# Image tokens through attention, then a top-one routed expert feed-forward

A Trainium2 kernel in raw Bass, and a series of changes to it. Each change is traced through the code, then its result is given.

The kernel normalises and embeds 128 images of 169 tokens each, applies attention over pairs of images, and scatters each token's row into `kept.by_expert` under its chosen expert. `plan` then pads each expert's region to whole slots of 256 rows and writes `table`: per slot the expert number and the first row, and for the first 83 slots a packed word of expert numbers. `experts` runs the 92 slots as a software pipeline whose stages sit on different engines at fixed lags: Sync loads rows, VectorE normalises and takes low halves, ScalarE takes high halves and the GELU, TensorE does transposes and both matmuls, and Pool scatters results. `steps` peels the first `PEEL` steps, loops eight steps per round, and unrolls the tail up to `SLOTS + LAST`. Every handover between engines inside `experts` is an explicit semaphore count, and `pay`, `o`, `gh`, `gl`, `g` and the PSUM banks are reused as rings guarded by those counts.

## The inputs

The reference program's inputs, by name, type and shape:

~~~text
x: float32 [128, 2, 104, 104]
L0_tok_gamma: float32 [10, 104, 104]
L0_tok_beta: float32 [10, 104, 104]
L0_tok_W: float32 [128, 10, 8, 8]
L0_tok_b: float32 [128]
L0_attn_Wq: float32 [128, 128]
L0_attn_Wv: float32 [128, 128]
L0_attn_Wk: float32 [128, 128]
L0_ffn_Ws: float32 [128, 8]
L0_ffn_bs: float32 [8]
L0_ffn_W1: float32 [8, 128, 512]
L0_ffn_b1: float32 [8, 512]
L0_ffn_W2: float32 [8, 512, 128]
L0_ffn_b2: float32 [8, 128]
~~~

## The kernel

This version passes the check below. Parts that the changes do not touch are left out, as marked.

~~~python
from contextlib import ExitStack
import numpy as np
import concourse.bass as bass
from concourse import mybir
F32 = mybir.dt.float32
BF16 = mybir.dt.bfloat16
F16 = mybir.dt.float16
I32 = mybir.dt.int32
ALU = mybir.AluOpType
ACT = mybir.ActivationFunctionType
AX = mybir.AxisListType
IMAGES = 128
D = 128
GRID = 13
TOKENS = GRID * GRID
ALL = IMAGES * TOKENS
VARIANTS = 5
PIXELS = 10 * 104 * 104
TOK_EPS = 1e-7
LN_EPS = 1e-5
GROUP_AT = [0, 4, 7, 10]
GROUP_N = [4, 3, 3, 3]
GROUPS = len(GROUP_AT)
ROW_UNROLL = 4
PARTS = 12
CHUNKS = [(0, 3), (3, 6), (6, 9), (9, 12), (12, 13)]
RUNS = [(0, 0, 1), (0, 1, 3), (1, 3, 6), (2, 6, 9), (3, 9, 12), (4, 12, 13)]
PE_CHUNK = 3
PAIRS = IMAGES // 2
HEAD = 105
TAIL = TOKENS - HEAD
PAIR = 2 * TOKENS
EXPERTS = 8
F = 512
FC = F // 128
SLOT = 256
REGION = ALL + SLOT
DUMMY = EXPERTS * REGION
SLOTS = (ALL + EXPERTS * (SLOT - 1)) // SLOT
PAY = D + 4
NOBODY = 1 << 20
SLOT_UNROLL = 8
RUN = SLOT_UNROLL + 2
WORDS = SLOTS - RUN + 1
OUT_RING = 4
W_SCALE = 64.0
MASKED = -30000.0
SCORE_SCALE = 0.25 / float(np.sqrt(np.float32(D)))
C_ID, C_UP, C_TRI, C_TRIT, C_MULT = 0, 128, 256, 384, 448
C_DESC, C_RUN0, C_ID0, C_HALF, C_SLOT = 457, 465, 473, 476, 478
C_END = C_SLOT + SLOTS
def constants():
    c = np.zeros((128, C_END), np.float32)
    k = np.arange(128)
    c[:, C_ID:C_ID + 128] = np.eye(128)
    c[:, C_UP:C_UP + 128] = k[:, None] < k[None, :]
    c[:, C_TRI:C_TRI + 128] = np.where(k[:, None] < k[None, :], 0.0, MASKED)
    c[:, C_TRIT:C_TRIT + 64] = np.where(k[:, None] % 64 < k[None, :64], 0.0, MASKED)
    r, s = k // 64, k // 32 % 2
    for a in range(3):
# ... lines 61 to 73 left out
    return c
def own_wait(eng, sem, value, passed):
    if not isinstance(value, int):
        value = eng.to_reg(value)
    eng.wait_ge(passed, 1)
    eng.wait_ge(sem, value)
class Kept:
    def __init__(self, nc):
        def sb(name, shape, dt=F32):
            return nc.alloc_sbuf_tensor(name, shape, dt)
        def dram(name, shape, dt=F32):
            return nc.dram_tensor(name, shape, dt, kind="Internal").ap()
        self.banks = [nc.alloc_psum_tensor(f"bank{i}", [128, 512], F32) for i in range(8)]
# ... lines 87 to 98 left out
    def col(self, at, n=1):
        return self.const[:, at:at + n]
class TokenizerRows:
    def __init__(self, nc, ctx, kept, a):
        self.xa = ctx.enter_context(nc.sbuf_tensor("x_aligned", [128, 2, GRID * IMAGES], F32))
        self.xo = ctx.enter_context(nc.sbuf_tensor("x_offset", [128, 4, (GRID + 1) * IMAGES], F32))
        self.gbr = ctx.enter_context(nc.sbuf_tensor("parts_row", [PARTS, 2, GRID * D], BF16))
        self.s_xa = [nc.alloc_semaphore(f"x_aligned_loaded{i}") for i in range(2)]
        self.s_xo = [nc.alloc_semaphore(f"x_offset_loaded{i}") for i in range(4)]
        self.s_gb = [nc.alloc_semaphore(f"parts_row_loaded{i}") for i in range(2)]
        self.xa_d = a["x_al"].rearrange("p r c b -> p (r c b)")
        self.xo_d = a["x_off"].rearrange("p r c b -> p (r c b)")
        self.gb_d = kept.gb
    def load_xa(self, eng, row, n):
        w = GRID * IMAGES
        eng.dma_start(self.xa[:, n % 2, :], self.xa_d[:, bass.ds(row * w, w)]).then_inc(self.s_xa[n % 2], 16)
    def load_parts(self, eng, row, n):
        w = GRID * D
        eng.dma_start(self.gbr[:, n % 2, :], self.gb_d[:, bass.ds(row * w, w)]).then_inc(self.s_gb[n % 2], 16)
    def load_xo(self, eng, row, n):
        w = (GRID + 1) * IMAGES
        eng.dma_start(self.xo[:, n % 4, :], self.xo_d[:, bass.ds(row * w, w)]).then_inc(self.s_xo[n % 4], 16)
def image_statistics(nc, kept, hnT, tok, rows_in, a):
    with ExitStack() as ctx:
        def sb(name, shape, dt=F32):
            return ctx.enter_context(nc.sbuf_tensor("stats_" + name, shape, dt))
        def sem(name):
            return nc.alloc_semaphore("stats_" + name)
        ROW = GRID * IMAGES
# ... lines 128 to 130 left out
        X_RUNS = [run for run in RUNS if run[0] < PE_CHUNK]
# ... lines 132 to 154 left out
        T_AT, T_N = [0, 128], [128, TOKENS - 128]
# ... lines 156 to 158 left out
        with nc.Block() as block:
# ... lines 160 to 188 left out
            @block.gpsimd
            def _(pool):
                nc.gpsimd.memset(mhalf[:, :], -0.5).then_inc(s_half, 1)
                pool.wait_ge(s_half, 1)
                pool.wait_ge(s_stp, 4)
                nc.gpsimd.tensor_tensor(tok["rstd"][:, :], s12[:, 5:6], mhalf[:, :], ALU.pow).then_inc(s_pow, 1)
            @block.scalar
            def _(act):
                for c, (lo, hi) in enumerate(CHUNKS):
                    act.wait_ge(s_x[c], 16)
                    if c >= 2:
                        act.wait_ge(s_sqred, sum(run[0] <= c - 2 for run in RUNS))
                        act.wait_ge(s_ssq, c - 1)
                    nc.scalar.activation(squares(c), x[:, lo:hi, :, :], ACT.Square).then_inc(s_sq, 1)
                act.wait_ge(s_inner, 1)
                nc.scalar.activation(inner[:, :], inner_ps[0:1, :], ACT.Copy).then_inc(s_inner_sb, 1)
            @block.vector
            def _(dve):
# ... lines 207 to 211 left out
                def link(ins):
                    nonlocal steps
                    steps += 1
                    ins.then_inc(s_ch, 1)
                    dve.wait_ge(s_ch, steps)
                for j in range(2):
                    n = T_N[j]
# ... lines 219 to 331 left out
def tokenizer(nc, kept, hnT, tok, rows_in):
    with ExitStack() as ctx:
        def sb(name, shape, dt=F32):
            return ctx.enter_context(nc.sbuf_tensor("tok_" + name, shape, dt))
        def sem(name):
            return nc.alloc_semaphore("tok_" + name)
# ... lines 338 to 354 left out
        RD = GRID * D
        def rows(eng, row):
            row(0, 0)
            with eng.Fori(0, (GRID - 1) // ROW_UNROLL) as i:
                for j in range(1, ROW_UNROLL + 1):
                    row(i, j)
        def lagged(i, j, g, lag):
            n = GROUPS * j + g - lag
            return None if n < 0 else (i, n // GROUPS, n % GROUPS)
        def drained(step, lag):
            i, j = (GRID - 1) // ROW_UNROLL - 1, ROW_UNROLL
            for n in range(lag):
                step(*lagged(i, j + 1, n, lag))
        def weights_free(eng, i, j, pj):
            before = GRID if pj == GRID - 1 else 4 if pj < 3 else 3
            if GRID * j + pj - before >= 0:
                eng.wait_ge(s_tok, GRID * (ROW_UNROLL * i + j) + pj - before + 1)
        def slot(pj):
            return 3 if pj == GRID - 1 else pj % 3
        with nc.Block() as block:
            @block.sync
            def _(sp):
                def store(pi, j):
                    sp.wait_ge(s_h, GROUPS * (pi + 1))
                    sp.dma_start(kept.h[:, bass.ds(pi * RD, RD)],
                                 hrow[:, j % 2, :, :].rearrange("p t d -> p (t d)")).then_inc(s_hst[j % 2], 16)
                def refill(i, j, last):
                    pi = ROW_UNROLL * i + j
                    sp.wait_ge(s_tok, GRID * pi)
                    if not last or pi + 1 < GRID:
                        rows_in.load_xa(sp, pi + 1, j + 1)
                        rows_in.load_parts(sp, pi + 1, j + 1)
                    if not last or pi + 3 < GRID + 1:
                        rows_in.load_xo(sp, pi + 3, j + 3)
                    store(pi - 1, j - 1)
                with sp.Fori(0, 2) as i:
                    for j in range(1, ROW_UNROLL + 1):
                        refill(i, j, False)
                for j in range(1, ROW_UNROLL + 1):
                    refill(2, j, True)
                store(GRID - 1, 0)
                sp.wait_ge(s_hst[0], 16 * 7)
                sp.wait_ge(s_hst[1], 16 * 6)
# ... lines 398 to 449 left out
                def normalise(i, j, g):
                    q = GROUPS * (ROW_UNROLL * i + j) + g
                    dve.wait_ge(s_rs, q + 1)
                    if GROUPS * j + g >= 2:
                        dve.wait_ge(s_tp, q - 1)
                    for n in range(GROUP_N[g]):
                        pj = GROUP_AT[g] + n
                        last = nc.vector.tensor_scalar(hn[:, g % 2, n, :], hrow[:, j % 2, pj, :],
                                                       mv[:, j % 2, pj, 0:1], rs[:, j % 2, pj:pj + 1],
                                                       ALU.subtract, ALU.mult)
                    last.then_inc(s_hn, 1)
# ... lines 461 to 482 left out
            @block.gpsimd
            def _(pool):
                pool.wait_ge(s_mh, 2)
                def row(i, j):
                    for g in range(GROUPS):
                        q = GROUPS * (ROW_UNROLL * i + j) + g
                        pj, n = GROUP_AT[g], GROUP_N[g]
                        pool.wait_ge(s_mv, q + 1)
                        if GROUPS * j + g > 0:
                            pool.wait_ge(s_rs, q)
                        nc.gpsimd.tensor_tensor(ve[:, 0:n], mv[:, j % 2, pj:pj + n, 1], eps[:, 0:n], ALU.add)\
                            .then_inc(s_ve, 1)
                        pool.wait_ge(s_ve, q + 1)
                        nc.gpsimd.tensor_tensor(rs[:, j % 2, pj:pj + n], ve[:, 0:n], mhalf[:, 0:n], ALU.pow)\
                            .then_inc(s_rs, 1)
                rows(pool, row)
            @block.tensor
            def _(pe):
                def transposes(i, j, g):
                    q = GROUPS * (ROW_UNROLL * i + j) + g
                    pe.wait_ge(s_hn, q + 1)
                    if GROUPS * j + g >= 2:
                        pe.wait_ge(s_hnT, q - 1)
                    for n in range(GROUP_N[g]):
                        last = nc.tensor.transpose(tp[g % 2][:, n * D:(n + 1) * D], hn[:, g % 2, n, :],
                                                   kept.col(C_ID, 128))
                    last.then_inc(s_tp, 1)
# ... lines 510 to 541 left out
def attention(nc, kept, hnT, ffn, a):
    with ExitStack() as ctx:
        def sb(name, shape, dt=F32):
            return ctx.enter_context(nc.sbuf_tensor("attn_" + name, shape, dt))
        def sem(name):
            return nc.alloc_semaphore("attn_" + name)
        RING = 4
# ... lines 549 to 577 left out
        N = [HEAD, HEAD, 128]
# ... lines 579 to 589 left out
        INITS = 19
        CHOICE, PLACE = 6, 5
        LAST = 5
        PEEL, UNROLL = 7, RING
        LOOPS = (PAIRS - PEEL) // UNROLL
        W_PARTS = FC
        W1_STEP, W2_STEP = 2, PAIRS - UNROLL * LOOPS
        def w_part(j, live):
            for w, first, here in ((0, W1_STEP, True), (1, W2_STEP, not live(0))):
                if here and first <= j < first + W_PARTS:
                    c, n = j - first, EXPERTS * D
                    hi, lo = (ffn[name][c][:, :] for name in (("w2_hi", "w2_lo") if w else ("w1_hi", "w1_lo")))
                    return w_ffn[:, c * n:(c + 1) * n], hi, lo, W_PARTS * w + c + 1
        def steps(eng, step):
            for n in range(PEEL):
                step(0, n, lambda lag, n=n: n >= lag)
            with eng.Fori(0, LOOPS) as i:
                for j in range(PEEL, PEEL + UNROLL):
                    step(i, j, lambda lag: True)
            for n in range(PEEL + UNROLL * LOOPS, PAIRS + LAST):
                step(LOOPS, n - UNROLL * LOOPS, lambda lag, n=n: n - lag < PAIRS)
        with nc.Block() as block:
            @block.sync
            def _(sp):
                def load(i, j):
                    p = RING * i + j
                    if j >= 2:
                        sp.wait_ge(s_h2, p - 1)
                    h = kept.h
                    sp.dma_start(hin[0:HEAD, j % 2, 0:2, :], h[bass.ds(2 * p, 2), 0:HEAD * D]
                                 .rearrange("b (t e) -> t b e", e=D)).then_inc(s_hin[j % 2], 16)
                    for k in range(2):
                        sp.dma_start(hin[TAIL * k:TAIL * (k + 1), j % 2, 2, :], h[bass.ds(2 * p + k, 1), HEAD * D:]
                                     .rearrange("b (t e) -> (b t) e", e=D)).then_inc(s_hin[j % 2], 16)
                def step(i, j, live):
                    if live(0):
                        load(i, j)
                    if j == 0:
                        sp.dma_start(b2[:, 0, :], a["b2"].broadcast_to([96, EXPERTS * D])).then_inc(s_b2, 16)
                    if j == 1:
                        sp.dma_start(w_ffn[:, :], a["w1"]).then_inc(s_w_ffn, 16)
                    if j == PEEL - 1:
                        sp.wait_ge(s_w_lo, W_PARTS)
                        sp.dma_start(w_ffn[:, :], a["w2"]).then_inc(s_w_ffn, 16)
                steps(sp, step)
            @block.gpsimd
            def _(pool):
                pool.wait_ge(s_init, INITS)
                last_row = pool.to_reg(DUMMY - 1)
                def rstd(i, j):
                    p = RING * i + j
                    pool.wait_ge(s_mv, p + 1)
                    o = pay[:, j % RING, :, :]
                    if j >= 1:
                        pool.wait_ge(s_rs, p)
                    nc.gpsimd.tensor_tensor(ve[:, :], o[:, :, D + 1], eps[:, :], ALU.add).then_inc(s_pool, 1)
                    if j >= RING:
                        number = o[:, :, D + 3].bitcast(I32)
                        nc.gpsimd.tensor_tensor(number, number, ring_tokens[:, :], ALU.add)
                    pool.wait_ge(s_pool, p + 1)
                    nc.gpsimd.tensor_tensor(o[:, :, D + 1], ve[:, :], mhalf[:, :], ALU.pow).then_inc(s_rs, 1)
                def scatter(i, j):
                    p = RING * i + j
                    own_wait(pool, s_placed, p + 1, s_init)
                    for k in range(3):
                        n = N[k]
                        nc.gpsimd.indirect_dma_start(
                            out=kept.by_expert[:, :],
                            out_offset=bass.IndirectOffsetOnAxis(ap=idx[0:n, j % RING, k:k + 1], axis=0),
                            in_=pay[0:n, j % RING, k, :], in_offset=None,
                            bounds_check=last_row, oob_is_err=False).then_inc(s_sc[j % RING], 16)
                def step(i, j, live):
                    if live(3):
                        rstd(i, j - 3)
                    if live(5):
                        scatter(i, j - 5)
                steps(pool, step)
                for scattered in s_sc:
                    pool.wait_ge(scattered, 48 * (PAIRS // RING))
            @block.scalar
            def _(act):
# ... lines 671 to 699 left out
                def normalise(i, j):
                    p = RING * i + j
                    act.wait_ge(s_shift, p + 1)
                    if j >= 2:
                        act.wait_ge(s_tps, p - 1)
                    for k in range(3):
                        n = N[k]
                        last = nc.scalar.activation(xn[0:n, j % 2, k, :], pay[0:n, j % RING, k, 0:D], ACT.Identity,
                                                    bias=shift[0:n, k:k + 1],
                                                    scale=pay[0:n, j % RING, k, D + 1:D + 2])
                    last.then_inc(s_xn, 1)
# ... lines 711 to 717 left out
                def exp_logits(i, j):
                    p = RING * i + j
                    act.wait_ge(s_choice, CHOICE * p + 3)
                    nc.scalar.activation(ex[:, j % 2, :, :], d[:, :, :], ACT.Exp).then_inc(s_ex, 1)
                def step(i, j, live):
                    if live(4):
                        copy_xT(i, j - 4)
                    if live(0):
                        copy_x(i, j)
                    if live(1):
                        tanh_qk(i, j - 1)
                    if live(3):
                        normalise(i, j - 3)
                    if live(4):
                        exp_logits(i, j - 4)
                    if live(1):
                        tanh_v(i, j - 1)
                        exp_scores(i, j - 1)
                    if (part := w_part(j, live)) is not None:
                        whole, hi, lo, parts = part
                        act.wait_ge(s_w_ffn, 16 if parts <= W_PARTS else 32)
                        nc.scalar.activation(hi, whole, ACT.Copy, scale=W_SCALE).then_inc(s_w_hi, 1)
                steps(act, step)
            @block.vector
            def _(dve):
# ... lines 743 to 792 left out
                def shifts(i, j):
# ... lines 794 to 798 left out
                    nc.vector.scalar_tensor_tensor(out=shift[:, :], in0=o[:, :, D], scalar=-1.0, in1=o[:, :, D + 1],
                                                   op0=ALU.mult, op1=ALU.mult).then_inc(s_shift, 1)
                def over_tiles(t):
                    return t[:, :].unsqueeze(1).broadcast_to([128, 3, EXPERTS])
                def over_experts(t):
                    return t[:, :].unsqueeze(2).broadcast_to([128, 3, EXPERTS])
                def place(i, j):
# ... lines 806 to 810 left out
                    if j >= 1:
                        dve.wait_ge(s_placed, p)
                    nc.vector.tensor_tensor(rr[:, :, :], rk, over_tiles(run), ALU.add).then_inc(s_place, 1)
                    dve.wait_ge(s_ex, p + 1)
                    nc.vector.tensor_reduce(se[:, 0, :], ex[:, j % 2, :, :], AX.X, ALU.add).then_inc(s_place, 1)
                    dve.wait_ge(s_place, done + 1)
                    nc.vector.tensor_tensor(rro[:, :, :], rr[:, :, :], oh[:, j % 2, :, :], ALU.mult)\
                        .then_inc(s_place, 1)
                    dve.wait_ge(s_place, done + 2)
                    nc.vector.tensor_scalar(se[:, 1, :], se[:, 0, :], W_SCALE, None, ALU.mult).then_inc(s_place, 1)
                    dve.wait_ge(s_place, done + 3)
                    nc.vector.tensor_reduce(pos[:, :], rro[:, :, :], AX.X, ALU.add).then_inc(s_place, 1)
                    nc.vector.tensor_tensor(run_next[:, :], run[:, :], rk_ps[:, 24:32], ALU.add)
                    dve.wait_ge(s_place, done + 4)
                    nc.vector.reciprocal(pay[:, j % RING, :, D + 2], se[:, 1, :])
                    dve.wait_ge(s_place, done + 5)
                    nc.vector.tensor_copy(idx[:, j % RING, :], pos[:, :]).then_inc(s_placed, 1)
                def step(i, j, live):
                    choosing, attended = live(4), live(2)
                    c, b = j - 4, j - 2
# ... lines 831 to 838 left out
                    if choosing:
                        dve.wait_ge(s_lg, RING * i + c + 1)
                        nc.vector.tensor_tensor(lb[:, :, :], lg, over_tiles(kept.b_s), ALU.add).then_inc(s_choice, 1)
                        dve.wait_ge(s_choice, chosen + 1)
                        nc.vector.tensor_reduce(m[:, :], lb[:, :, :], AX.X, ALU.max).then_inc(s_choice, 1)
# ... lines 844 to 851 left out
                    if attended:
                        dve.wait_ge(s_ops, RING * i + b + 1)
                        nc.vector.tensor_scalar(den[:, 0, :], o[:, :, D], 1e-30, None, ALU.max).then_inc(s_den, 1)
                    if choosing:
                        dve.wait_ge(s_choice, chosen + 3)
                        nc.vector.scalar_tensor_tensor(out=w[:, :, :], in0=d[:, :, :], scalar=0.0, in1=desc,
                                                       op0=ALU.is_equal, op1=ALU.mult).then_inc(s_choice, 1)
                    if attended:
                        dve.wait_ge(s_den, den_steps + 1)
# ... lines 861 to 896 left out
            def _(pe):
# ... lines 898 to 951 left out
                def transposes(i, j):
                    p = RING * i + j
                    pe.wait_ge(s_xn, p + 1)
                    if j >= 1:
                        pe.wait_ge(s_xT, p)
                    for k in range(3):
                        n = N[k]
                        last = nc.tensor.transpose(t_ps[:, k * D:k * D + n], xn[0:n, j % 2, k, :],
                                                   kept.const[0:n, C_ID:C_ID + n])
                    last.then_inc(s_tps, 1)
# ... lines 962 to 970 left out
                def ranks(i, j):
# ... lines 972 to 984 left out
                    last.then_inc(s_rk, 1)
                def step(i, j, live):
                    if live(1):
                        queries_keys(i, j - 1)
                    if live(4):
                        logits(i, j - 4)
                    if live(2):
                        attend(i, j - 2)
                    if live(1):
                        values(i, j - 1)
                        scores(i, j - 1)
                    if live(3):
                        transposes(i, j - 3)
                    if live(4):
                        ranks(i, j - 4)
                steps(pe, step)
def plan(nc, kept, table):
    with ExitStack() as ctx:
        def sb(name, shape, dt=F32):
            return ctx.enter_context(nc.sbuf_tensor("plan_" + name, shape, dt))
        def sem(name):
            return nc.alloc_semaphore("plan_" + name)
        run_i = sb("run_i", [1, EXPERTS], I32)
        n_i = sb("slots_i", [1, 2, EXPERTS], I32)
        f = sb("expert_rows", [1, 8, EXPERTS])
        le = sb("expert_order", [1, EXPERTS, EXPERTS])
        nle = sb("slots_before", [1, EXPERTS, EXPERTS])
        ge = sb("slot_past_expert", [1, SLOTS, EXPERTS])
        gd = sb("slot_jumps", [1, SLOTS, EXPERTS])
        sl = sb("slot_rows", [1, 8, SLOTS])
        wi = sb("words_i", [1, 3, WORDS], I32)
        pad = sb("padding", [128, 2, PAY])
        s_pad, s_p, s_fill = sem("padding_set"), sem("plan_step"), sem("padding_stored")
        with nc.Block() as block:
            @block.sync
            def _(sp):
                sp.wait_ge(s_pad, 2)
                rows = kept.by_expert
                sp.dma_start(rows[DUMMY:DUMMY + SLOT, :].rearrange("(p k) c -> p k c", k=2), pad[:, :, :])\
                    .then_inc(s_fill, 16)
                sp.wait_ge(s_p, 1)
                for x in range(EXPERTS):
                    at = sp.value_load(run_i[0:1, x:x + 1], min_val=0, max_val=DUMMY - SLOT)
                    sp.dma_start(rows[bass.ds(at, SLOT), :].rearrange("(p k) c -> p k c", k=2), pad[:, :, :])\
                        .then_inc(s_fill, 16)
                sp.wait_ge(s_fill, 16 * (EXPERTS + 1))
            @block.vector
            def _(dve):
                nc.vector.memset(pad[:, :, 0:D + 3], 0.0).then_inc(s_pad, 1)
                nc.vector.memset(pad[:, :, D + 3:PAY].bitcast(I32), NOBODY).then_inc(s_pad, 1)
                count = 0
                def link(ins):
                    nonlocal count
                    count += 1
                    ins.then_inc(s_p, 1)
                    dve.wait_ge(s_p, count)
# ... lines 1041 to 1053 left out
                link(nc.vector.tensor_tensor(nle[:, :, :], le[:, :, :], f[:, 2, :].unsqueeze(1).broadcast_to(sq),
                                             ALU.mult))
                link(nc.vector.tensor_reduce(f[:, 3, :], nle[:, :, :], AX.X, ALU.add))
                link(nc.vector.tensor_scalar(f[:, 4, :], f[:, 2, :], -float(SLOT), float(REGION), ALU.mult, ALU.add))
                se = [1, SLOTS, EXPERTS]
                s = c[0:1, C_SLOT:C_SLOT + SLOTS]
                link(nc.vector.tensor_tensor(ge[:, :, :], f[:, 3, :].unsqueeze(1).broadcast_to(se),
                                             s.unsqueeze(2).broadcast_to(se), ALU.is_le))
                link(nc.vector.tensor_reduce(sl[:, 0, :], ge[:, :, :], AX.X, ALU.add))
                link(nc.vector.tensor_scalar(sl[:, 1, :], sl[:, 0, :], float(EXPERTS - 1), None, ALU.min))
                link(nc.vector.tensor_copy(table[:, 0, :], sl[:, 1, :]))
                for n, (to, of) in ((1, (5, 1)), (2, (6, 5)), (4, (7, 6))):
                    width = SLOTS + 1 - 2 * n
                    link(nc.vector.scalar_tensor_tensor(out=sl[:, to, 0:width], in0=sl[:, of, n:n + width],
                                                        scalar=float(EXPERTS ** n), in1=sl[:, of, 0:width],
                                                        op0=ALU.mult, op1=ALU.add))
                link(nc.vector.tensor_copy(wi[:, 0, :], sl[:, 7, 0:WORDS]))
                link(nc.vector.tensor_copy(wi[:, 1, :], sl[:, 5, RUN - 2:RUN - 2 + WORDS]))
                link(nc.vector.tensor_scalar(wi[:, 2, :], wi[:, 1, :], 3 * (RUN - 2), None, ALU.logical_shift_left))
                link(nc.vector.tensor_tensor(table[:, 2, 0:WORDS], wi[:, 0, :], wi[:, 2, :], ALU.bitwise_or))
                link(nc.vector.tensor_tensor(gd[:, :, :], ge[:, :, :], f[:, 4, :].unsqueeze(1).broadcast_to(se),
                                             ALU.mult))
                link(nc.vector.tensor_reduce(sl[:, 2, :], gd[:, :, :], AX.X, ALU.add))
                link(nc.vector.scalar_tensor_tensor(out=sl[:, 3, :], in0=s, scalar=float(SLOT), in1=sl[:, 2, :],
                                                    op0=ALU.mult, op1=ALU.add))
                link(nc.vector.tensor_scalar(sl[:, 4, :], sl[:, 3, :], float(DUMMY), None, ALU.min))
                link(nc.vector.tensor_copy(table[:, 1, :], sl[:, 4, :]))
def experts(nc, kept, table, ffn, out):
    with ExitStack() as ctx:
        def sb(name, shape, dt=F32):
            return ctx.enter_context(nc.sbuf_tensor("ffn_" + name, shape, dt))
        def sem(name):
            return nc.alloc_semaphore("ffn_" + name)
# ... lines 1087 to 1091 left out
        HALVES = 4
        gh = sb("gelu_hi", [128, HALVES, FC, SLOT], F16)
        gl = sb("gelu_lo", [128, HALVES, FC, SLOT], F16)
        o = sb("out_rows", [128, OUT_RING, 2, D])
        up_ps = [kept.banks[0:2], kept.banks[2:4]]
        down_ps, t_ps = kept.banks[4:6], kept.banks[6:8]
        s_in = [sem(f"rows_loaded{i}") for i in range(SLOT_UNROLL)]
        s_xn, s_t, s_hi, s_lo = sem("x_n"), sem("x_t_ps"), sem("x_hi"), sem("x_lo")
        s_up, s_g, s_ghi, s_glo = sem("up_ps"), sem("gelu"), sem("gelu_hi"), sem("gelu_lo")
        s_down, s_o = sem("down_ps"), sem("out_rows")
        s_st = [sem(f"stored{i}") for i in range(OUT_RING)]
        LAST = 4
        PEEL = OUT_RING + LAST
        LOOPS = (SLOTS - PEEL) // SLOT_UNROLL
        def steps(eng, step, round_begins=lambda i: None):
            for n in range(PEEL):
                step(0, n, lambda lag, n=n: n >= lag)
            with eng.Fori(0, LOOPS) as i:
                round_begins(i)
                for j in range(PEEL, PEEL + SLOT_UNROLL):
                    step(i, j, lambda lag: True)
            for n in range(PEEL + SLOT_UNROLL * LOOPS, SLOTS + LAST):
                step(LOOPS, n - SLOT_UNROLL * LOOPS, lambda lag, n=n: n - lag < SLOTS)
        def stores(i, j):
            return SLOT_UNROLL // OUT_RING * i + j // OUT_RING + 1
        def expert(eng, s):
            return eng.value_load(table[0:1, 0, bass.ds(s, 1)], min_val=0, max_val=EXPERTS - 1)
        with nc.Block() as block:
            @block.sync
            def _(sp):
                def load(i, j):
                    s = SLOT_UNROLL * i + j
                    at = sp.value_load(table[0:1, 1, bass.ds(s, 1)], min_val=0, max_val=DUMMY)
                    if j >= SLOT_UNROLL:
                        sp.wait_ge(s_st[j % OUT_RING], 32 * stores(i, j - SLOT_UNROLL))
                    sp.dma_start(pay[:, j % SLOT_UNROLL, :, :], kept.by_expert[bass.ds(at, SLOT), :]
                                 .rearrange("(k p) c -> p k c", k=2)).then_inc(s_in[j % SLOT_UNROLL], 16)
                for j in range(SLOT_UNROLL):
                    load(0, j)
                with sp.Fori(0, SLOTS // SLOT_UNROLL - 1) as i:
                    for j in range(SLOT_UNROLL, 2 * SLOT_UNROLL):
                        load(i, j)
                for j in range(SLOT_UNROLL, SLOT_UNROLL + SLOTS % SLOT_UNROLL):
                    load(SLOTS // SLOT_UNROLL - 1, j)
            @block.gpsimd
            def _(pool):
                last_row = pool.to_reg(ALL - 1)
                def store(i, j):
                    s = SLOT_UNROLL * i + j
                    own_wait(pool, s_o, s + 1, s_xn)
                    for k in range(2):
                        nc.gpsimd.indirect_dma_start(
                            out=out[:, :], out_offset=bass.IndirectOffsetOnAxis(
                                ap=pay[:, j % SLOT_UNROLL, k, D + 3:D + 4].bitcast(I32), axis=0),
                            in_=o[:, j % OUT_RING, k, :], in_offset=None,
                            bounds_check=last_row, oob_is_err=False).then_inc(s_st[j % OUT_RING], 16)
                steps(pool, lambda i, j, live: live(4) and store(i, j - 4))
                for s in range(SLOTS - OUT_RING, SLOTS):
                    pool.wait_ge(s_st[s % OUT_RING], 32 * stores(0, s))
            @block.scalar
            def _(act):
                nc.scalar.preload_act_table(ACT.Gelu)
                def high(i, j):
                    s = SLOT_UNROLL * i + j
                    act.wait_ge(s_t, s + 1)
                    if j >= 2:
                        act.wait_ge(s_up, 2 * (s - 1))
                    nc.scalar.activation(xh[:, j % 2, :], t_ps[j % 2][:, 0:SLOT], ACT.Copy).then_inc(s_hi, 1)
                def gelu(i, j):
                    s = SLOT_UNROLL * i + j
                    x = expert(act, s)
                    if j >= 2:
                        act.wait_ge(s_glo, s - 1)
                    for c in range(FC):
                        if c % 2 == 0:
                            act.wait_ge(s_up, 2 * s + c // 2 + 1)
                        last = nc.scalar.activation(g[:, j % 2, c, :],
                                                    up_ps[j % 2][c // 2][:, c % 2 * SLOT:(c % 2 + 1) * SLOT],
                                                    ACT.Gelu, bias=kept.b1[:, bass.ds(x * FC + c, 1)],
                                                    scale=1.0 / W_SCALE)
                    last.then_inc(s_g, 1)
                def gelu_high(i, j):
                    s = SLOT_UNROLL * i + j
                    act.wait_ge(s_g, s + 1)
                    if j >= HALVES:
                        act.wait_ge(s_down, s - HALVES + 1)
                    nc.scalar.activation(gh[:, j % HALVES, :, :], g[:, j % 2, :, :], ACT.Copy).then_inc(s_ghi, 1)
                def step(i, j, live):
                    if live(1):
                        high(i, j - 1)
                    if live(3):
                        gelu_high(i, j - 3)
                    if live(2):
                        gelu(i, j - 2)
                steps(act, step)
            @block.vector
            def _(dve):
                def normalise(i, j):
                    s = SLOT_UNROLL * i + j
                    dve.wait_ge(s_in[j % SLOT_UNROLL], 16 * (i + j // SLOT_UNROLL + 1))
                    if j >= 2:
                        dve.wait_ge(s_t, s - 1)
                    p = pay[:, j % SLOT_UNROLL, :, :]
                    for k in range(2):
                        last = nc.vector.tensor_scalar(xn[:, j % 2, k, :], p[:, k, 0:D], p[:, k, D:D + 1],
                                                       p[:, k, D + 1:D + 2], ALU.subtract, ALU.mult)
                    last.then_inc(s_xn, 1)
                def low(i, j):
                    s = SLOT_UNROLL * i + j
                    dve.wait_ge(s_hi, s + 1)
                    if j >= 2:
                        dve.wait_ge(s_up, 2 * (s - 1))
                    nc.vector.tensor_tensor(xl[:, j % 2, :], t_ps[j % 2][:, 0:SLOT], xh[:, j % 2, :], ALU.subtract)\
                        .then_inc(s_lo, 1)
                def gelu_low(i, j):
                    s = SLOT_UNROLL * i + j
                    dve.wait_ge(s_ghi, s + 1)
                    if j >= HALVES:
                        dve.wait_ge(s_down, s - HALVES + 1)
                    nc.vector.tensor_tensor(gl[:, j % HALVES, :, :], g[:, j % 2, :, :], gh[:, j % HALVES, :, :],
                                            ALU.subtract)\
                        .then_inc(s_glo, 1)
                def finish(i, j):
                    s = SLOT_UNROLL * i + j
                    dve.wait_ge(s_down, s + 1)
                    if j >= OUT_RING:
                        dve.wait_ge(s_st[j % OUT_RING], 32 * stores(i, j - OUT_RING))
                    p = pay[:, j % SLOT_UNROLL, :, :]
                    for k in range(2):
                        last = nc.vector.scalar_tensor_tensor(out=o[:, j % OUT_RING, k, :], in0=down_ps[j % 2][:, k * D:(k + 1) * D],
                                                              scalar=p[:, k, D + 2:D + 3], in1=p[:, k, 0:D],
                                                              op0=ALU.mult, op1=ALU.add)
                    last.then_inc(s_o, 1)
                def step(i, j, live):
                    if live(0):
                        normalise(i, j)
                    if live(1):
                        low(i, j - 1)
                    if live(3):
                        gelu_low(i, j - 3)
                    if live(4):
                        finish(i, j - 4)
                steps(dve, step)
            @block.tensor
            def _(pe):
                def transposes(i, j):
                    s = SLOT_UNROLL * i + j
                    pe.wait_ge(s_xn, s + 1)
                    if j >= 2:
                        pe.wait_ge(s_lo, s - 1)
                    for k in range(2):
                        last = nc.tensor.transpose(t_ps[j % 2][:, k * D:(k + 1) * D], xn[:, j % 2, k, :],
                                                   kept.col(C_ID, 128))
                    last.then_inc(s_t, 1)
                def up(i, j, x):
                    s = SLOT_UNROLL * i + j
                    pe.wait_ge(s_lo, s + 1)
                    if j >= 2:
                        pe.wait_ge(s_g, s - 1)
                    for c in range(FC):
                        u = up_ps[j % 2][c // 2][:, c % 2 * SLOT:(c % 2 + 1) * SLOT]
                        hi, lo = (ffn[n][c][:, bass.ds(x * D, D)] for n in ("w1_hi", "w1_lo"))
                        nc.tensor.matmul(u, hi, xh[:, j % 2, :], start=True, stop=False)
                        nc.tensor.matmul(u, hi, xl[:, j % 2, :], start=False, stop=False)
                        last = nc.tensor.matmul(u, lo, xh[:, j % 2, :], start=False, stop=True)
                        if c % 2 == 1:
                            last.then_inc(s_up, 1)
                def down(i, j, x):
                    s = SLOT_UNROLL * i + j
                    pe.wait_ge(s_glo, s + 1)
                    if j >= 2:
                        pe.wait_ge(s_o, s - 1)
                    o = down_ps[j % 2][:, 0:2 * D].rearrange("p (k e) -> p k e", k=2)
                    nc.tensor.matmul(o, kept.share[:, :], kept.b2[:, bass.ds(x * D, D)].unsqueeze(1)
                                     .broadcast_to([96, 2, D]), start=True, stop=False)
                    for k in range(2):
                        for c in range(FC):
                            ghi, glo = (t[:, j % HALVES, c, k * 128:(k + 1) * 128] for t in (gh, gl))
                            whi, wlo = (ffn[n][c][:, bass.ds(x * D, D)] for n in ("w2_hi", "w2_lo"))
                            nc.tensor.matmul(o[:, k, :], ghi, whi, start=False, stop=False)
                            nc.tensor.matmul(o[:, k, :], ghi, wlo, start=False, stop=False)
                            last = nc.tensor.matmul(o[:, k, :], glo, whi, start=False,
                                                    stop=k == 1 and c == FC - 1)
                    last.then_inc(s_down, 1)
                word = None
                def load_word(i):
                    nonlocal word
                    word = pe.value_load(table[0:1, 2, bass.ds(SLOT_UNROLL * i + PEEL - 4, 1)], min_val=0,
                                         max_val=EXPERTS ** RUN - 1)
                def expert_of(i, j):
                    if isinstance(i, int):
                        return expert(pe, SLOT_UNROLL * i + j)
                    return (word >> 3 * (j - PEEL + 4)) & (EXPERTS - 1)
                def step(i, j, live):
                    if live(1):
                        transposes(i, j - 1)
                    if live(2):
                        up(i, j - 2, expert_of(i, j - 2))
                    if live(4):
                        down(i, j - 4, expert_of(i, j - 4))
                steps(pe, step, load_word)
def build(nc, out, **a):
    kept = Kept(nc)
    with nc.sbuf_tensor("hnT", [128, ALL], F32) as hnT:
        with ExitStack() as ctx:
            def sb(name, shape, dt=F32):
                return ctx.enter_context(nc.sbuf_tensor(name, shape, dt))
            tok = {"w": sb("w_tok_sb", [128, VARIANTS, D]), "gamma": sb("gamma_sb", [128, TOKENS, VARIANTS]),
                   "rstd": sb("rstd_image", [128, 1]), "stT": sb("image_parts_T", [PARTS, IMAGES], BF16)}
            rows_in = TokenizerRows(nc, ctx, kept, a)
            image_statistics(nc, kept, hnT, tok, rows_in, a)
            tokenizer(nc, kept, hnT, tok, rows_in)
        with nc.sbuf_tensor("slot_table", [1, 3, SLOTS], I32) as table, ExitStack() as ctx:
            ffn = {n: [ctx.enter_context(nc.sbuf_tensor(f"{n}{c}", [128, EXPERTS * D], F16)) for c in range(FC)]
                   for n in ("w1_hi", "w1_lo", "w2_hi", "w2_lo")}
            attention(nc, kept, hnT, ffn, a)
            plan(nc, kept, table)
            experts(nc, kept, table, ffn, out)
def kernel(x, L0_tok_gamma, L0_tok_beta, L0_tok_W, L0_tok_b, L0_attn_Wq, L0_attn_Wv, L0_attn_Wk,
           L0_ffn_Ws, L0_ffn_bs, L0_ffn_W1, L0_ffn_b1, L0_ffn_W2, L0_ffn_b2):
    import concourse.bacc as bacc
    from concourse.bass_utils import run_bass_kernel_spmd
    def patches(p, g):
# ... lines 1315 to 1339 left out
    aps = {n: nc.dram_tensor(n, v.shape, F32, kind="ExternalInput").ap() for n, v in arrays.items()}
    out = nc.dram_tensor("out", (ALL, D), F32, kind="ExternalOutput").ap()
# ... lines 1342 to 1345 left out
~~~

## The check

Each version is built for the chip and then run in the instruction-level simulator with its race detector on. The run must end, and the outputs must be finite and agree with the reference within bounds. A version can fail by a data race (a PSUM bank conflict among them), a semaphore race, a deadlock, NaN or inf, wrong values, a read of memory that it has not written, or a refusal by the build. The simulator fills memory that was never written with NaN and refuses most reads of bytes that still belong to an earlier tile.

## Change 1, to the kernel above

~~~diff
--- before.py
+++ after.py
@@ -40,8 +40,7 @@
 PAY = D + 4
 NOBODY = 1 << 20
 SLOT_UNROLL = 8
-RUN = SLOT_UNROLL + 2
-WORDS = SLOTS - RUN + 1
+WORDS = SLOTS - SLOT_UNROLL + 1
 OUT_RING = 4
 W_SCALE = 64.0
 MASKED = -30000.0
@@ -1011,8 +1010,7 @@
         nle = sb("slots_before", [1, EXPERTS, EXPERTS])
         ge = sb("slot_past_expert", [1, SLOTS, EXPERTS])
         gd = sb("slot_jumps", [1, SLOTS, EXPERTS])
-        sl = sb("slot_rows", [1, 8, SLOTS])
-        wi = sb("words_i", [1, 3, WORDS], I32)
+        sl = sb("slot_rows", [1, 7, SLOTS])
         pad = sb("padding", [128, 2, PAY])
         s_pad, s_p, s_fill = sem("padding_set"), sem("plan_step"), sem("padding_stored")
         with nc.Block() as block:
@@ -1062,15 +1060,11 @@
                 link(nc.vector.tensor_reduce(sl[:, 0, :], ge[:, :, :], AX.X, ALU.add))
                 link(nc.vector.tensor_scalar(sl[:, 1, :], sl[:, 0, :], float(EXPERTS - 1), None, ALU.min))
                 link(nc.vector.tensor_copy(table[:, 0, :], sl[:, 1, :]))
-                for n, (to, of) in ((1, (5, 1)), (2, (6, 5)), (4, (7, 6))):
-                    width = SLOTS + 1 - 2 * n
-                    link(nc.vector.scalar_tensor_tensor(out=sl[:, to, 0:width], in0=sl[:, of, n:n + width],
-                                                        scalar=float(EXPERTS ** n), in1=sl[:, of, 0:width],
+                for n, (to, of) in ((1, (5, 1)), (2, (6, 5)), (4, (5, 6))):
+                    link(nc.vector.scalar_tensor_tensor(out=sl[:, to, 0:SLOTS - n], in0=sl[:, of, n:SLOTS],
+                                                        scalar=float(EXPERTS ** n), in1=sl[:, of, 0:SLOTS - n],
                                                         op0=ALU.mult, op1=ALU.add))
-                link(nc.vector.tensor_copy(wi[:, 0, :], sl[:, 7, 0:WORDS]))
-                link(nc.vector.tensor_copy(wi[:, 1, :], sl[:, 5, RUN - 2:RUN - 2 + WORDS]))
-                link(nc.vector.tensor_scalar(wi[:, 2, :], wi[:, 1, :], 3 * (RUN - 2), None, ALU.logical_shift_left))
-                link(nc.vector.tensor_tensor(table[:, 2, 0:WORDS], wi[:, 0, :], wi[:, 2, :], ALU.bitwise_or))
+                link(nc.vector.tensor_copy(table[:, 2, 0:WORDS], sl[:, 5, 0:WORDS]))
                 link(nc.vector.tensor_tensor(gd[:, :, :], ge[:, :, :], f[:, 4, :].unsqueeze(1).broadcast_to(se),
                                              ALU.mult))
                 link(nc.vector.tensor_reduce(sl[:, 2, :], gd[:, :, :], AX.X, ALU.add))
@@ -1100,7 +1094,7 @@
         s_up, s_g, s_ghi, s_glo = sem("up_ps"), sem("gelu"), sem("gelu_hi"), sem("gelu_lo")
         s_down, s_o = sem("down_ps"), sem("out_rows")
         s_st = [sem(f"stored{i}") for i in range(OUT_RING)]
-        LAST = 4
+        LAST = 5
         PEEL = OUT_RING + LAST
         LOOPS = (SLOTS - PEEL) // SLOT_UNROLL
         def steps(eng, step, round_begins=lambda i: None):
@@ -1145,7 +1139,7 @@
                                 ap=pay[:, j % SLOT_UNROLL, k, D + 3:D + 4].bitcast(I32), axis=0),
                             in_=o[:, j % OUT_RING, k, :], in_offset=None,
                             bounds_check=last_row, oob_is_err=False).then_inc(s_st[j % OUT_RING], 16)
-                steps(pool, lambda i, j, live: live(4) and store(i, j - 4))
+                steps(pool, lambda i, j, live: live(5) and store(i, j - 5))
                 for s in range(SLOTS - OUT_RING, SLOTS):
                     pool.wait_ge(s_st[s % OUT_RING], 32 * stores(0, s))
             @block.scalar
@@ -1177,10 +1171,10 @@
                         act.wait_ge(s_down, s - HALVES + 1)
                     nc.scalar.activation(gh[:, j % HALVES, :, :], g[:, j % 2, :, :], ACT.Copy).then_inc(s_ghi, 1)
                 def step(i, j, live):
+                    if live(3):
+                        gelu_high(i, j - 3)
                     if live(1):
                         high(i, j - 1)
-                    if live(3):
-                        gelu_high(i, j - 3)
                     if live(2):
                         gelu(i, j - 2)
                 steps(act, step)
@@ -1223,14 +1217,14 @@
                                                               op0=ALU.mult, op1=ALU.add)
                     last.then_inc(s_o, 1)
                 def step(i, j, live):
+                    if live(5):
+                        finish(i, j - 5)
+                    if live(3):
+                        gelu_low(i, j - 3)
+                    if live(1):
+                        low(i, j - 1)
                     if live(0):
                         normalise(i, j)
-                    if live(1):
-                        low(i, j - 1)
-                    if live(3):
-                        gelu_low(i, j - 3)
-                    if live(4):
-                        finish(i, j - 4)
                 steps(dve, step)
             @block.tensor
             def _(pe):
@@ -1273,23 +1267,23 @@
                             last = nc.tensor.matmul(o[:, k, :], glo, whi, start=False,
                                                     stop=k == 1 and c == FC - 1)
                     last.then_inc(s_down, 1)
-                word = None
-                def load_word(i):
-                    nonlocal word
-                    word = pe.value_load(table[0:1, 2, bass.ds(SLOT_UNROLL * i + PEEL - 4, 1)], min_val=0,
-                                         max_val=EXPERTS ** RUN - 1)
-                def expert_of(i, j):
+                words = {}
+                def load_words(i):
+                    for lag in (2, 5):
+                        words[lag] = pe.value_load(table[0:1, 2, bass.ds(SLOT_UNROLL * i + PEEL - lag, 1)], min_val=0,
+                                                   max_val=EXPERTS ** SLOT_UNROLL - 1)
+                def expert_of(i, j, lag):
                     if isinstance(i, int):
-                        return expert(pe, SLOT_UNROLL * i + j)
-                    return (word >> 3 * (j - PEEL + 4)) & (EXPERTS - 1)
+                        return expert(pe, SLOT_UNROLL * i + j - lag)
+                    return (words[lag] >> 3 * (j - PEEL)) & (EXPERTS - 1)
                 def step(i, j, live):
+                    if live(5):
+                        down(i, j - 5, expert_of(i, j, 5))
                     if live(1):
                         transposes(i, j - 1)
                     if live(2):
-                        up(i, j - 2, expert_of(i, j - 2))
-                    if live(4):
-                        down(i, j - 4, expert_of(i, j - 4))
-                steps(pe, step, load_word)
+                        up(i, j - 2, expert_of(i, j, 2))
+                steps(pe, step, load_words)
 def build(nc, out, **a):
     kept = Kept(nc)
     with nc.sbuf_tensor("hnT", [128, ALL], F32) as hnT:
~~~

It packs eight expert numbers per word instead of ten, builds the words in `sl` with widths `SLOTS - n`, reads two per round on the tensor engine, and reorders the stages with `finish`, `down` and `store` at lag 5. Two things are to be checked: whether every column of `sl` that the doubling steps read has been written, and whether the reordered stages' semaphore waits form no cycle.

`SLOTS` is (21632 + 2040) // 256 = 92, so a row of `sl` has columns 0 to 91. At n = 1 the step reads row 1, filled over all 92 columns by the `ALU.min` line, and writes `sl[:, 5, 0:91]`. At n = 2, `in0=sl[:, of, n:SLOTS]` is row 5, columns 2 to 91. Column 91 of row 5 has had no write since `plan` allocated `sl`, after attention's `ExitStack` had released its tensors, so this read meets bytes of an earlier tensor and is refused. At n = 4, row 6's columns 90 and 91 would fail likewise.

On a chip no harm follows: the stray values in row 6's columns 89 to 91 reach row 5's columns from 85 on, while the copy takes 0 to 84.

In step n of `experts`, `down`, `transposes` and `up` need VectorE work of steps n-1 and n-2; `finish` follows that `down`, `low` follows `high`, which follows that `transposes`. No wait points forward, so there is no cycle. `plan` fails before any of it.

Verdict: it reads memory that it has not written, or goes out of bounds.

Result: the version read memory that it had not written, or went out of bounds.

~~~text
RuntimeError: Attempt to read data for sbuf tensor plan_slot_rows (id: 105) accessed memory that's potentially conflicting with
  - attn_tanh_qk (line 544, 
~~~

## Change 2, to the kernel above

~~~diff
--- before.py
+++ after.py
@@ -1062,15 +1062,12 @@
                 link(nc.vector.tensor_reduce(sl[:, 0, :], ge[:, :, :], AX.X, ALU.add))
                 link(nc.vector.tensor_scalar(sl[:, 1, :], sl[:, 0, :], float(EXPERTS - 1), None, ALU.min))
                 link(nc.vector.tensor_copy(table[:, 0, :], sl[:, 1, :]))
-                for n, (to, of) in ((1, (5, 1)), (2, (6, 5)), (4, (7, 6))):
+                for n, (to, of) in ((1, (5, 1)), (2, (6, 5)), (4, (5, 6))):
                     width = SLOTS + 1 - 2 * n
                     link(nc.vector.scalar_tensor_tensor(out=sl[:, to, 0:width], in0=sl[:, of, n:n + width],
                                                         scalar=float(EXPERTS ** n), in1=sl[:, of, 0:width],
                                                         op0=ALU.mult, op1=ALU.add))
-                link(nc.vector.tensor_copy(wi[:, 0, :], sl[:, 7, 0:WORDS]))
-                link(nc.vector.tensor_copy(wi[:, 1, :], sl[:, 5, RUN - 2:RUN - 2 + WORDS]))
-                link(nc.vector.tensor_scalar(wi[:, 2, :], wi[:, 1, :], 3 * (RUN - 2), None, ALU.logical_shift_left))
-                link(nc.vector.tensor_tensor(table[:, 2, 0:WORDS], wi[:, 0, :], wi[:, 2, :], ALU.bitwise_or))
+                link(nc.vector.tensor_copy(table[:, 2, 0:WORDS], sl[:, 5, 0:WORDS]))
                 link(nc.vector.tensor_tensor(gd[:, :, :], ge[:, :, :], f[:, 4, :].unsqueeze(1).broadcast_to(se),
                                              ALU.mult))
                 link(nc.vector.tensor_reduce(sl[:, 2, :], gd[:, :, :], AX.X, ALU.add))
@@ -1100,7 +1097,7 @@
         s_up, s_g, s_ghi, s_glo = sem("up_ps"), sem("gelu"), sem("gelu_hi"), sem("gelu_lo")
         s_down, s_o = sem("down_ps"), sem("out_rows")
         s_st = [sem(f"stored{i}") for i in range(OUT_RING)]
-        LAST = 4
+        LAST = 5
         PEEL = OUT_RING + LAST
         LOOPS = (SLOTS - PEEL) // SLOT_UNROLL
         def steps(eng, step, round_begins=lambda i: None):
@@ -1145,7 +1142,7 @@
                                 ap=pay[:, j % SLOT_UNROLL, k, D + 3:D + 4].bitcast(I32), axis=0),
                             in_=o[:, j % OUT_RING, k, :], in_offset=None,
                             bounds_check=last_row, oob_is_err=False).then_inc(s_st[j % OUT_RING], 16)
-                steps(pool, lambda i, j, live: live(4) and store(i, j - 4))
+                steps(pool, lambda i, j, live: live(5) and store(i, j - 5))
                 for s in range(SLOTS - OUT_RING, SLOTS):
                     pool.wait_ge(s_st[s % OUT_RING], 32 * stores(0, s))
             @block.scalar
@@ -1177,10 +1174,10 @@
                         act.wait_ge(s_down, s - HALVES + 1)
                     nc.scalar.activation(gh[:, j % HALVES, :, :], g[:, j % 2, :, :], ACT.Copy).then_inc(s_ghi, 1)
                 def step(i, j, live):
+                    if live(3):
+                        gelu_high(i, j - 3)
                     if live(1):
                         high(i, j - 1)
-                    if live(3):
-                        gelu_high(i, j - 3)
                     if live(2):
                         gelu(i, j - 2)
                 steps(act, step)
@@ -1223,14 +1220,14 @@
                                                               op0=ALU.mult, op1=ALU.add)
                     last.then_inc(s_o, 1)
                 def step(i, j, live):
+                    if live(5):
+                        finish(i, j - 5)
+                    if live(3):
+                        gelu_low(i, j - 3)
+                    if live(1):
+                        low(i, j - 1)
                     if live(0):
                         normalise(i, j)
-                    if live(1):
-                        low(i, j - 1)
-                    if live(3):
-                        gelu_low(i, j - 3)
-                    if live(4):
-                        finish(i, j - 4)
                 steps(dve, step)
             @block.tensor
             def _(pe):
@@ -1273,23 +1270,23 @@
                             last = nc.tensor.matmul(o[:, k, :], glo, whi, start=False,
                                                     stop=k == 1 and c == FC - 1)
                     last.then_inc(s_down, 1)
-                word = None
-                def load_word(i):
-                    nonlocal word
-                    word = pe.value_load(table[0:1, 2, bass.ds(SLOT_UNROLL * i + PEEL - 4, 1)], min_val=0,
-                                         max_val=EXPERTS ** RUN - 1)
-                def expert_of(i, j):
+                words = {}
+                def load_words(i):
+                    for lag in (2, 5):
+                        words[lag] = pe.value_load(table[0:1, 2, bass.ds(SLOT_UNROLL * i + PEEL - lag, 1)], min_val=0,
+                                                   max_val=EXPERTS ** SLOT_UNROLL - 1)
+                def expert_of(i, j, lag):
                     if isinstance(i, int):
-                        return expert(pe, SLOT_UNROLL * i + j)
-                    return (word >> 3 * (j - PEEL + 4)) & (EXPERTS - 1)
+                        return expert(pe, SLOT_UNROLL * i + j - lag)
+                    return (words[lag] >> 3 * (j - PEEL)) & (EXPERTS - 1)
                 def step(i, j, live):
+                    if live(5):
+                        down(i, j - 5, expert_of(i, j, 5))
                     if live(1):
                         transposes(i, j - 1)
                     if live(2):
-                        up(i, j - 2, expert_of(i, j - 2))
-                    if live(4):
-                        down(i, j - 4, expert_of(i, j - 4))
-                steps(pe, step, load_word)
+                        up(i, j - 2, expert_of(i, j, 2))
+                steps(pe, step, load_words)
 def build(nc, out, **a):
     kept = Kept(nc)
     with nc.sbuf_tensor("hnT", [128, ALL], F32) as hnT:
~~~

It builds eight-slot words in row 5 of `sl`, reads two of them per round on the tensor engine, and reorders the stages with `finish`, `down` and `store` at lag 5. Two things are to be checked: whether `words[lag]` shifted by `3 * (j - PEEL)` gives the expert of slot `j - lag`, and whether the reordered stages' waits on `s_down`, `s_glo` and `s_lo` can always be met.

With `SLOTS` = 92 the widths are 91, 89 and 85, and each step reads columns that the previous one wrote (1 to 91, 2 to 90, 4 to 88). Row 5's column s ends as eight expert digits, slot s lowest. Its maximum, 8^8 - 1, lies below 2^24, where VectorE's fp32 is exact (the Trainium skill, "VectorE: DVE Perf Modes"). `load_words` reads column 8i + 9 - lag, at most 79, and the copy fills 83. Digit j - 9 of that word is slot 8i + j - lag, the one asked for.

In step n, TensorE's `down(n-5)` needs `gelu_low(n-5)` and `finish(n-7)`, both of step n-2. `transposes(n-1)` needs `low(n-3)`, and `up(n-2)` needs `low(n-2)`, from steps n-2 and n-1. `gelu_high(n-3)` and `gelu_low(n-3)` need `down(n-7)`, step n-2. `finish(n-5)` needs the `down` that heads the same step and the store of slot n-9, from Pool's step n-4. `low(n-1)` needs `high(n-1)`, which needs that step's `transposes`. No wait points forward, and the tail runs to n = 96, so lag 5 reaches slot 91.

Verdict: it passes the check.

Result: the version passed the check.

## Change 3, on top of change 2

~~~diff
--- before.py
+++ after.py
@@ -40,8 +40,7 @@
 PAY = D + 4
 NOBODY = 1 << 20
 SLOT_UNROLL = 8
-RUN = SLOT_UNROLL + 2
-WORDS = SLOTS - RUN + 1
+WORDS = SLOTS - SLOT_UNROLL + 1
 OUT_RING = 4
 W_SCALE = 64.0
 MASKED = -30000.0
@@ -1011,8 +1010,7 @@
         nle = sb("slots_before", [1, EXPERTS, EXPERTS])
         ge = sb("slot_past_expert", [1, SLOTS, EXPERTS])
         gd = sb("slot_jumps", [1, SLOTS, EXPERTS])
-        sl = sb("slot_rows", [1, 8, SLOTS])
-        wi = sb("words_i", [1, 3, WORDS], I32)
+        sl = sb("slot_rows", [1, 7, SLOTS])
         pad = sb("padding", [128, 2, PAY])
         s_pad, s_p, s_fill = sem("padding_set"), sem("plan_step"), sem("padding_stored")
         with nc.Block() as block:
~~~

It removes `RUN` and `wi`, sets `WORDS` to `SLOTS - SLOT_UNROLL + 1`, and shrinks `sl` from eight rows to seven. Two things are to be checked: whether the last doubling step writes all `WORDS` columns of row 5 that the copy into `table` reads, and whether no remaining line uses `RUN`, `wi` or a row of `sl` past the sixth index.

`WORDS` becomes 92 - 8 + 1 = 85. The doubling steps have widths 91, 89 and 85: the first writes row 5's columns 0 to 90, the second reads 2 to 90 of them and writes row 6's 0 to 88, and the third reads 4 to 88 and writes row 5's 0 to 84. Each is passed through `link`, which makes VectorE wait for its completion before the next. `table[:, 2, 0:WORDS]` then copies columns 0 to 84, exactly those the third step wrote, into a row of 92. `load_words` reads columns 8i + 7 and 8i + 4 with i up to 9, at most 79, so both lie in the copied part.

The printed lines of the version it starts from name `RUN` and `wi` only in the definitions deleted here; the copy reads `sl` directly, and the value load's bound uses `SLOT_UNROLL`. The rows of `sl` in use are 0 to 4, then 5 and 6 in the loop, so seven rows hold every index.

Verdict: it passes the check.

Result: the version passed the check.

## Change 4, to the kernel above

~~~diff
--- before.py
+++ after.py
@@ -1067,10 +1067,7 @@
                     link(nc.vector.scalar_tensor_tensor(out=sl[:, to, 0:width], in0=sl[:, of, n:n + width],
                                                         scalar=float(EXPERTS ** n), in1=sl[:, of, 0:width],
                                                         op0=ALU.mult, op1=ALU.add))
-                link(nc.vector.tensor_copy(wi[:, 0, :], sl[:, 7, 0:WORDS]))
-                link(nc.vector.tensor_copy(wi[:, 1, :], sl[:, 5, RUN - 2:RUN - 2 + WORDS]))
-                link(nc.vector.tensor_scalar(wi[:, 2, :], wi[:, 1, :], 3 * (RUN - 2), None, ALU.logical_shift_left))
-                link(nc.vector.tensor_tensor(table[:, 2, 0:WORDS], wi[:, 0, :], wi[:, 2, :], ALU.bitwise_or))
+                link(nc.vector.tensor_copy(table[:, 2, 0:WORDS], sl[:, 5, 0:WORDS]))
                 link(nc.vector.tensor_tensor(gd[:, :, :], ge[:, :, :], f[:, 4, :].unsqueeze(1).broadcast_to(se),
                                              ALU.mult))
                 link(nc.vector.tensor_reduce(sl[:, 2, :], gd[:, :, :], AX.X, ALU.add))
~~~

It replaces the four instructions that assemble ten-slot words through `wi` with one copy of row 5 of `sl` into row 2 of `table`, leaving the tensor engine's decoding unchanged. Two things are to be checked: whether each word in `table[:, 2, :]` holds every expert that `expert_of` shifts out of it, and whether row 5 is written over all `WORDS` columns that the copy reads.

Row 5 of `sl` is written by the n = 1 step alone: `sl[:, 5, s]` is the expert of slot s plus 8 times that of slot s + 1. The third step still writes row 7, which no instruction now reads. So each word in `table[:, 2, :]` carries two experts in bits 0 to 5 and zeros above. `load_word` takes column 8i + 4, and `expert_of` shifts by `3 * (j - PEEL + 4)` with `PEEL` = 8. In the loop `up` passes j from 6 to 13, shifts of 6 to 27, so it always gets 0: slots 6 to 85 all use expert 0's `w1_hi` and `w1_lo`. `down` passes j from 4 to 11; shifts 0 and 3 are right, and the other six of each round, 60 slots in all, take expert 0's second weights and bias. Every slot of another expert among these is computed with the wrong matrices.

Row 5 is written over columns 0 to 90 and the copy reads 0 to 82, so nothing unwritten is read. No semaphore depends on the words: the run ends with finite, wrong outputs.

Verdict: it gives wrong values.

Result: the version gave wrong values.

~~~text
output 0 (128, 169, 128): relative error 5.198e-01 (under 2e-2 is asked for); farthest at (82, 94, 63): 1.2473883628845215 for -1.3258332014083862
~~~

## Change 5, on top of change 3

~~~diff
--- before.py
+++ after.py
@@ -1095,7 +1095,7 @@
         s_up, s_g, s_ghi, s_glo = sem("up_ps"), sem("gelu"), sem("gelu_hi"), sem("gelu_lo")
         s_down, s_o = sem("down_ps"), sem("out_rows")
         s_st = [sem(f"stored{i}") for i in range(OUT_RING)]
-        LAST = 5
+        LAST = 4
         PEEL = OUT_RING + LAST
         LOOPS = (SLOTS - PEEL) // SLOT_UNROLL
         def steps(eng, step, round_begins=lambda i: None):
~~~

It lowers `LAST` in `experts` from 5 to 4, which also lowers `PEEL` by one, with `down`, `finish` and `store` still at lag 5. Two things are to be checked: whether `steps` runs the lag-5 stages for every slot whose `s_st` count the final waits require, and whether `finish` inside the loop always waits on `s_st` before it overwrites `o`.

With `LAST` = 4, `PEEL` is 8, `LOOPS` is (92 - 8) // 8 = 10 and the tail is `range(88, 96)`. At n = 95 `live(5)` admits slot 90, so `down`, `finish` and `store` never run for slot 91. Each store adds 2 × 16 = 32 to `s_st[s % OUT_RING]`. `s_st[3]` serves slots 3, 7, ..., 87, which is 22 slots and 704. Pool's closing loop asks each semaphore for `32 * stores(0, s)` = 32 × 23 = 736. Slots 88, 89 and 90 satisfy the first three; for s = 91 the 23rd pair of scatters is never issued by Pool itself, which has left `steps`. The wait cannot pass and the Block cannot end.

In the loop `finish` begins at j - 5 = 3, so slot 8i + 3 skips the `s_st` wait. Its place in `o` was last read by the store of slot 8i - 1, which `load` of slot 8i + 7 awaits as `s_st[3]` >= 64i. VectorE's `normalise` of slot 8i + 7 waits for that load one step before this `finish`, so the overwrite is ordered.

Verdict: it deadlocks.

Result: the version deadlocked.

~~~text
DeadlockException: Deadlock detected!
simulate(): machine quiescent with 5 timeline(s) still parked — deadlock:
  The program has branches, so an instruction said to be still to come may never run.
  Core 0: PL is stuck at I-10670 (UnconditionalBranch, just after kernel.py:1138): ffn_stored3 (Sem208) is 704 and must be >= 736. Everything found on this core that adds to it has run; PL I-7267 (DMACopy, kernel.py:1138) is the last in program order.
  Core 0: PE is stuck at I-10677 (EventSemaphore, just after kernel.py:1268): barrier_Pool_Activation_PE_DVE_SP_release (Sem97) is 0 and must be >= 1. PL I-10684 (EventSemaphore) would add 4, but comes 3 instructions after I-10670, where PL is stuck.
[cut]
~~~
